# A change to a kernel

A Trainium2 kernel in raw Bass. Each change is traced through the code before it is run; then its result is given, and at the end why.

## The inputs

From the reference program:

~~~python
kernel_name = 'mk_decoder_preln_d1_seqx_r4_d7d0c3'
~~~

The reference program's inputs, by name, type and shape:

~~~text
x: float32 [16, 256, 256]
ctx_1024: float32 [16, 256, 256]
L0_attn_Wq: float32 [256, 256]
L0_attn_Wk: float32 [256, 256]
L0_attn_Wv: float32 [256, 256]
L0_attn_Wo: float32 [256, 256]
L0_attn_omega: float32 [128, 64]
L0_attn_W1: float32 [256, 1024]
L0_attn_b1: float32 [1024]
L0_attn_W2: float32 [1024, 256]
L0_attn_b2: float32 [256]
L0_attn_gamma: float32 [256]
L0_attn_beta: float32 [256]
L0_xattn_edge_index: int32 [2, 16]
L0_xattn_Wq: float32 [256, 256]
L0_xattn_bq: float32 [256]
L0_xattn_Wk: float32 [256, 256]
L0_xattn_bk: float32 [256]
L0_xattn_Wv: float32 [256, 256]
L0_xattn_bv: float32 [256]
L0_ffn_Wg: float32 [16, 256]
L0_ffn_W1: float32 [16, 256, 176]
L0_ffn_W2: float32 [16, 176, 256]
L0_ffn_W3: float32 [16, 256, 176]
~~~

## The kernel

This version passes the check below. Parts that the changes do not touch are left out, as marked.

~~~python
from contextlib import ExitStack
import concourse.bass as bass
from concourse import mybir
F32 = mybir.dt.float32
F32R = mybir.dt.float32r
I32 = mybir.dt.int32
BF16 = mybir.dt.bfloat16
ALU = mybir.AluOpType
ACT = mybir.ActivationFunctionType
AX_X = mybir.AxisListType.X
P = 128
LN_EPS = 1e-5
ATTN_LN_EPS = 1e6
FEAT_EPS = 1e-6
def decoder(nc, x, ctxT, WqT, WkT, Wv, Wo, omegaT, W1, b1, W2, b2, gamma, beta,
            xWqT, xbq, xWkT, xbk, xWvT, xbv, WgT, E1, E3, E2, out):
    NSEQ, S, D = x.shape
    DC = D // P
    TS = S // P
# ... lines 20 to 22 left out
    FF = W1.shape[1]
    FC = FF // P
    NE = WgT.shape[1]
    INTER = E1.shape[2]
    IR = INTER - P
# ... lines 28 to 32 left out
    PHI_SCALE = float(M) ** -0.5
    PROJ_SCALE = float(DH) ** -0.25
    V1W = DH + 1
    ATW = S + P
# ... lines 37 to 60 left out
    with ExitStack() as stack:
# ... lines 62 to 66 left out
        b1_sb = sb("b1_sb", [P, FC])
# ... lines 68 to 77 left out
        before = sb("before", [P, P])
# ... lines 79 to 129 left out
        X = sb1("X", [P, NT, D])
        wq, wk = (cut(pair(n, DC * H * M), "p (c n) -> p c n", c=DC) for n in ("wq", "wk"))
        wv, wo = (cut(pair(n, DC * D), "p (c n) -> p c n", c=DC) for n in ("wv", "wo"))
        phi = sb1("phi", [P, 4, H, M])
        qpT = sb1("qpT", [P, H, S])
        kpT = sb1("kpT", [P, H, S])
        xnT, attnT = (cut(pair(n, DC * S), "p (c s) -> p c s", c=DC) for n in ("xnT", "attnT"))
        attn_cols = 2 * (2 * DC * H * M + 2 * DC * D) + 4 * H * M + 2 * H * S + 4 * DC * S
        up_cols = NE * 2 * INTER
        assert 2 * up_cols <= attn_cols
        w1 = cut(pair("w1", DC * FF), "p (c n) -> p c n", c=DC)
        hT = cut(pair("hT", DC * S), "p (c s) -> p c s", c=DC)
        w2 = cut(pair("w2", FC * D), "p (c n) -> p c n", c=FC)
        hidden_cols = 2 * (DC * FF + DC * S)
# ... lines 144 to 149 left out
        fT = cut(pair("fT", FC * S), "p (f s) -> p f s", f=FC)
        part_raw = sb1("part_raw", [P, UP + 2 * D])
        part_rest_hi = sb1("part_rest_hi", [P, D], F32R)
        xwv = cut(pair("xwv", DC * D), "p (c n) -> p c n", c=DC)
        y = sb1("y", [P, TS, D])[:, :, :]
        attn = y
        freed_cols += 2 * FC * S + UP + 3 * D + 2 * DC * D + TS * D
# ... lines 157 to 159 left out
        xn2T, qT, v2, prT, ctx = (cut(pair(n, DC * S), "p (c s) -> p c s", c=DC) for n in (
            "xn2T", "qT", "v2", "prT", "ctx"))
        freed_cols += 2 * DC * S
        xwq = cut(pair("xwq", DC * D), "p (c n) -> p c n", c=DC)
        xn2, pr, ctx_raw = (sb1(n, [P, TS, D])[:, :, :] for n in ("xn2", "pr", "ctx_raw"))
# ... lines 165 to 171 left out
        relu_v1 = sb1("relu_v1", [P, 4 * S + TS * H * V1W])
        relu = relu_v1[:, 0:4 * S].rearrange("p (a b s) -> p a b s", a=2, b=2)
        v1 = relu_v1[:, 4 * S:].rearrange("p (t h d) -> p t h d", t=TS, h=H)
        assert TS * TOPK * RW <= 4 * S + TS * H * V1W
# ... lines 176 to 209 left out
        ps = stack.enter_context(nc.psum_tensor("ps", [P, 8, 512], F32))
# ... lines 211 to 222 left out
        xnT_hi, attnT_hi, hT_hi, xn2T_hi, qT_hi, v2_hi, prT_hi, ctx_hi = (sem(f"{n}_hi_ready") for n in (
            "xnT", "attnT", "hT", "xn2T", "qT", "v2", "prT", "ctx"))
# ... lines 225 to 231 left out
        xn_ready, z_ready, xn2_ready, xn3_ready = sem("xn_ready"), sem("z_ready"), sem("xn2_ready"), sem("xn3_ready")
# ... lines 233 to 239 left out
        attnT_ps, attnT_ready = sem("attnT_ps"), sem("attnT_ready")
        wo_ps, y_ready = sem("wo_ps"), sem("y_ready")
        zT_ps, hT_ready = sem("zT_ps"), sem("hT_ready")
        w1_ps, relu_ready, fT_ready = sem("w1_ps"), sem("relu_ready"), sem("fT_ready")
        w2_ps, xb2_ready, x1_ready = sem("w2_ps"), sem("xb2_ready"), sem("x1_ready")
        xn2T_ps, xn2T_ready = sem("xn2T_ps"), sem("xn2T_ready")
        q_ps, qT_ready = sem("q_ps"), sem("qT_ready")
        score_ps, snmax_ready, pr_ready, rsum_ready = (sem(n) for n in (
            "score_ps", "snmax_ready", "pr_ready", "rsum_ready"))
        v2_ps, v2_ready, prT_ps, prT_ready = sem("v2_ps"), sem("v2_ready"), sem("prT_ps"), sem("prT_ready")
        av_ps, xbv_ready, x2_ready = sem("av_ps"), sem("xbv_ready"), sem("x2_ready")
# ... lines 251 to 255 left out
        (zeroed, oh_ready, rank_ps, counts_ready, hot_used, place_ready, placed,
         gap_ready, egap_ready, row_ready, expert_ps, plan_ready) = (sem(n) for n in (
             "zeroed", "oh_ready", "rank_ps", "counts_ready", "hot_used",
# ... lines 259 to 277 left out
        def hold(eng, s, value):
            eng.wait_ge(s, value)
# ... lines 280 to 318 left out
        def split_hi_of(p):
            hi = X[:, bass.ds(p[2], 4), :].rearrange("p t d -> p (t d)").bitcast(F32R)
            rest = part_rest_hi[0:IR, :] if p[3] is None else X[0:IR, p[2] + 4, :].bitcast(F32R)
            return hi[:, UP:UP + D], hi[:, 0:UP], rest
        block = stack.enter_context(nc.Block())
        @block.sync
        def _(sp):
# ... lines 326 to 339 left out
            load(b1_sb[:, :], b1, ffn_loaded)
# ... lines 341 to 384 left out
            def turn(i, a, f, b, r, nxt):
                last_ffn = isinstance(i, int) and i == NSEQ
# ... lines 387 to 451 left out
        def _(pool):
# ... lines 453 to 464 left out
            for lo in (0, S):
# ... lines 466 to 483 left out
            def root(n, seq, eps):
                pool.wait_ge(mv_ready[n], seq + 1)
                pool.tensor_tensor(veps[:, n, :], mv[:, n, :, 1], eps[:, :], ALU.add).then_inc(veps_ready[n], 1)
                pool.wait_ge(veps_ready[n], seq + 1)
                pool.tensor_tensor(rstd[:, n, :], veps[:, n, :], halfneg[:, :], ALU.pow).then_inc(rstd_ready[n], 1)
            def add_bias(seq, row, after, done):
                hold(pool, after, seq + 1)
                xs = X[:, tiles_of(seq), :]
                pool.tensor_tensor(xs, xs, row[:, :].unsqueeze(1).broadcast_to([P, TS, D]), ALU.add).then_inc(done, 1)
            def split_ctx(seq):
                hold(pool, ctx_loaded, (seq + 1) * 16)
                pool.tensor_copy(ctx[0], ctx_raw).then_inc(ctx_hi, 1)
                hold(pool, ctx_hi, seq + 1)
                pool.tensor_tensor(ctx[1], ctx_raw, ctx[0].bitcast(F32), ALU.subtract).then_inc(ctx_ready, 1)
# ... lines 498 to 503 left out
            def place_rows(r):
                step = [0]
                def then(ins):
                    step[0] += 1
                    ins.then_inc(ranked, 1)
                    pool.wait_ge(ranked, r * RANK_STEPS + step[0])
                pool.wait_ge(counts_ready, r + 1)
                then(pool.tensor_tensor(carry[:, 1, :], carry[:, 0, :], counts[:, TS, :], ALU.add))
                then(pool.tensor_tensor(upto[:, :, :], carry[:, :, :], counts[:, 0:TS, :], ALU.add))
                then(pool.tensor_tensor(carry[:, 0, :], carry[:, 1, :], counts[:, TS + 1, :], ALU.add))
# ... lines 514 to 518 left out
                while n > 1:
                    n //= 2
                    then(pool.tensor_tensor(sums[:, :, :, 0:n], sums[:, :, :, 0:n], sums[:, :, :, n:2 * n], ALU.add))
# ... lines 522 to 545 left out
            def turn(i, a, f, b, r, nxt):
# ... lines 547 to 552 left out
                if first(i):
                    for c in range(2):
                        half = slice(c * FC // 2, (c + 1) * FC // 2)
                        pool.wait_ge(split_hi, N_ATTN_SPLIT + 2 + (c + 1))
                        pool.tensor_tensor(w2[1][:, half, :], raw_w2[:, half, :], w2[0][:, half, :].bitcast(F32),
                                           ALU.subtract).then_inc(pool_split_lo, 1)
                    pool.wait_ge(split_hi, N_ATTN_SPLIT + 5)
                    pool.tensor_tensor(xwv[1], raw_xv[:, :, :], xwv[0].bitcast(F32), ALU.subtract)\
# ... lines 561 to 569 left out
                last_ffn = isinstance(i, int) and i == NSEQ
                last_cross = isinstance(i, int) and i == NSEQ + 1
                last_turn = isinstance(i, int) and i == NSEQ + 2
                if b is not None and not last_cross:
                    add_bias(b, bv_sb, xn2_ready, xbv_ready)
                    if last_ffn:
                        load_experts_up()
                    if not (isinstance(b, int) and b == NSEQ - 1):
                        hold(pool, v2_ps, b + 1)
                        pool.wait_ge(score_ps, b + 1)
# ... lines 580 to 584 left out
                if r is not None and not last_ffn and not buffer_of(r):
# ... lines 586 to 590 left out
                if b is not None and not last_ffn:
                    root(3, b, eps_ln)
                if r is not None and not last_ffn:
# ... lines 594 to 596 left out
                if last_ffn:
# ... lines 598 to 600 left out
                if last_ffn:
# ... lines 602 to 606 left out
            def load_experts_up():
                pool.wait_ge(parts_kept, NE * 6 * 16 + 16)
                pool.wait_ge(wo_ps, NSEQ)
# ... lines 610 to 612 left out
                pool.wait_ge(w1_ps, NSEQ * 4)
# ... lines 614 to 618 left out
            def load_experts_last():
                pool.wait_ge(score_ps, NSEQ)
# ... lines 621 to 632 left out
            def scatter(s, u):
# ... lines 634 to 636 left out
                pool.indirect_dma_start(out_rows, bass.IndirectOffsetOnAxis(sidx[:, u:u + 1], 0), yg[:, u, :], None,
                                        bounds_check=NT * P - 1, oob_is_err=False, compute_op=ALU.add).then_inc(scattered[u], 16)
            in_groups(lambda s, u, last: scatter(s, u), pool)
        @block.tensor
        def _(pe):
            def mm(out_, lhsT, rhs, start=True, stop=True):
                return pe.matmul(out_, lhsT, rhs, start=start, stop=stop)
            def keep_clock(bank, n):
                for _ in range(n):
                    mm(ps[:, bank, 0:S], ident[:, :], mask[:, 0:S])
            def turn_tiles(bank, src):
                for c in range(DC):
                    for t in range(TS):
                        lo = c * S + t * P
                        last = pe.transpose(ps[:, bank, lo:lo + P], src[:, t, c * P:(c + 1) * P], ident[:, :])
                return last
            def mm3(out_, lhsT, rhs, at_l, at_r, start, stop):
                mm(out_, lhsT[0][at_l], rhs[0][at_r], start, False)
                mm(out_, lhsT[0][at_l], rhs[1][at_r], False, False)
# ... lines 656 to 666 stand in the diff
                    for c in range(DC):
                        last = mm3(ps[:, bank, e * S:(e + 1) * S], w, srcT, cols(c, e * P, P), cols(c, 0, S),
                                   c == 0, c == DC - 1)
                return last
            def fuse(n):
                for c in range(DC):
                    for h in range(H):
                        lo = n * H * D + h * D + c * P
                        last = mm(ps[:, 2 * n + c, h * M:(h + 1) * M], raw_wT[:, lo:lo + P], raw_wT[:, 2 * H * D:])
                    last.then_inc(fused_ps, 1)
            def beta_w1(lo, hi):
                for ff in range(lo, hi):
                    for c in range(DC):
                        last = mm(ps[:, 4, ff:ff + 1], raw_w1[:, c, ff * P:(ff + 1) * P], bet_sb[:, c:c + 1],
# ... lines 681 to 690 left out
            def score_weights():
                pe.wait_ge(cross_w_ready, 3)
                for c in range(DC):
                    for e in range(DC):
                        mm(ps[:, 6, c * D:(c + 1) * D], nat_q[:, e, c * P:(c + 1) * P], nat_k[:, e, :],
                           e == 0, e == DC - 1)
                for c in range(DC):
                    for e in range(DC):
                        mm(ps[:, 7, D + c:D + c + 1], nat_k[:, e, c * P:(c + 1) * P], bq_sb[:, e:e + 1],
                           e == 0, e == DC - 1)
                for t in range(TS):
                    for e in range(DC):
                        mm(ps[:, 7, D + DC + t:D + DC + t + 1], bk_rows[:, e, :], bq_sb[:, e:e + 1],
                           e == 0, e == DC - 1)
                for e in range(DC):
                    last = mm(ps[:, 7, 0:D], bk_rows[:, e, :], nat_q[:, e, :], e == 0, e == DC - 1)
# ... lines 707 to 713 left out
            def router(b, bank):
                pe.wait_ge(xn3T_ready, b + 1)
                for t in range(TS):
                    for c in range(DC):
                        last = mm(ps[:, bank, t * NE:(t + 1) * NE], xn3T[:, c, t * P:(t + 1) * P], wg_sb[:, c, :],
                                  c == 0, c == DC - 1)
                last.then_inc(logit_ps, 1)
            def turn(i, a, f, b, r, nxt):
                last_ffn = isinstance(i, int) and i == NSEQ
                last_cross = isinstance(i, int) and i == NSEQ + 1
                def project(g, w):
                    t = g % TS
                    for c in range(DC):
                        last = mm3(ps[:, g, :], xnT, w, cols(c, t * P, P), cols(c, 0, H * M), c == 0, c == DC - 1)
# ... lines 728 to 736 stand in the diff
                        pe.wait_ge(split_lo, 4)
                    pe.wait_ge(xnT_ready, a + 1)
                    by_token(5, xnT, wv).then_inc(v_ps, 1)
# ... lines 740 to 754 stand in the diff
                    project(1, wq)
                if last_ffn:
                    keep_clock(0, 2)
                if f is not None:
                    pe.wait_ge(z_ready, f + 1)
                    turn_tiles(4, y).then_inc(zT_ps, 1)
                if last_cross:
                    turn_router_rows(b - 1, 0)
                if b is not None:
                    pe.wait_ge(xn2T_ready, b + 1)
                    by_feature(6, xn2T, xwq).then_inc(q_ps, 1)
                if last_cross:
                    router(b - 1, 1)
                if f is not None:
# ... lines 769 to 788 stand in the diff
                    pe.wait_ge(oh_ready, r + 1)
                    oh_rows = oh[:, :, :].rearrange("p t e -> p (t e)")
                    mm(ps[:, 5, 0:TS * NE], before_01[:, :], oh_rows)
                    mm(ps[:, 5, TS * NE:2 * TS * NE], ones_01[:, :], oh_rows).then_inc(rank_ps, 1)
                if f is not None:
                    if a is not None:
                        pe.wait_ge(phi_ready, a * 4 + 2)
                    ffn_in(2, 0)
                if f is not None:
                    ffn_in(3, 1)
                if a is not None:
                    if f is not None:
                        pe.wait_ge(relu_ready, f * 4 + 2)
                    if first(a):
                        pe.wait_ge(split_lo, N_ATTN_SPLIT)
                    project(2, wk)
                    project(3, wk)
                if isinstance(i, int) and i == NSEQ + 2:
# ... lines 807 to 814 stand in the diff
                                   ff == 0, ff == FC - 1)
                    return last
                if f is not None:
                    pe.wait_ge(fT_ready, f * 4 + 2)
                    ffn_out(0, 0, FC // 2)
                if last_cross:
                    keep_clock(2, 5)
                if b is not None:
                    pe.wait_ge(pr_ready, b + 1)
                    turn_tiles(7, pr).then_inc(prT_ps, 1)
                if f is not None:
                    pe.wait_ge(fT_ready, f * 4 + 4)
                    ffn_out(0, FC // 2, FC)
                if last_ffn:
                    ffn_out(1, 0, FC).then_inc(w2_ps, 1)
                    count_choices()
                def turn_phi(g0, done):
                    pe.wait_ge(phi_ready, a * 4 + (g0 + 2))
                    for h in range(H):
                        for t in range(TS):
                            last = pe.transpose(ps[:, g0 + h // 2, h % 2 * S + t * P:h % 2 * S + (t + 1) * P],
                                                phi[:, g0 + t, h, :], ident[:, :])
                        if h % 2:
                            last.then_inc(done, 1)
                if a is not None:
                    turn_phi(0, qpT_ps)
                    turn_phi(2, kpT_ps)
                if f is not None and not last_ffn:
                    ffn_out(1, 0, 2)
# ... lines 844 to 852 stand in the diff
                    pe.wait_ge(qpT_ready, a + 1)
                    pe.wait_ge(kpT_ready, a + 1)
                    for h in range(H):
                        mm(ps[:, h, 0:S], kpT[:, h, 0:P], qpT[:, h, :])
                        mm(ps[:, h, S:ATW], kpT[:, h, P:S], qpT[:, h, P:S]).then_inc(aT_ps, 1)
                if f is not None and not last_ffn:
                    ffn_out(1, 2, FC // 2)
                if a is not None:
                    pe.wait_ge(v1_ready, a + 1)
                    for h in range(H):
                        pe.wait_ge(aT_ready, a * 4 + (h + 1 if h > 1 else 2))
                        col = slice(h * V1W, (h + 1) * V1W)
                        mm(ps[:, 0, col], aT[:, h, 0:P], v1[:, 0, h, :])
                        mm(ps[:, 1, col], aT[:, h, P:S], v1[:, 0, h, :], True, False)
                        last = mm(ps[:, 1, col], aT[:, h, S:ATW], v1[:, 1, h, :], False, True)
# ... lines 868 to 871 left out
                if f is not None and not last_ffn:
                    ffn_out(1, FC // 2, FC - 2)
                if last_cross:
                    keep_clock(2, 7)
                if b is not None and not last_ffn:
                    turn_router_rows(b, 7)
                if last_cross:
                    keep_clock(2, 1)
                if first(i):
                    turn_cross_weights()
                    beta_w1(4, FC).then_inc(b1_ps, 1)
                if nxt is not None:
                    if r is not None:
                        pe.wait_ge(counts_ready, r + 1)
                    turn_next(nxt)
                if a is not None:
                    pe.wait_ge(attn_ready, a + 1)
                    turn_tiles(2, attn).then_inc(attnT_ps, 1)
                if f is not None and not last_ffn:
                    ffn_out(1, FC - 2, FC).then_inc(w2_ps, 1)
# ... lines 892 to 899 stand in the diff
            pe.wait_ge(const_ready, N_CONST)
            fuse(0)
            turn_next(0)
            fuse(1)
            in_turns(pe, turn)
            keep_clock(2, 9)
            pe.wait_ge(row_ready, 1)
            mm(ps[0:1, 1, 0:P], expert_of_tile[:, :], ident[:, :])
            mm(ps[0:1, 1, P:2 * P], row_g[:, :], ident[:, :]).then_inc(expert_ps, 1)
            pe.wait_ge(em_loaded, 16 * 4)
            pe.wait_ge(plan_ready, 1)
            expert_at = {}
            def expert_of(s, u, keep):
                e = expert_at.pop(u, None)
                if e is None:
                    e = nc.values_load_multi_w_load_instructions(
                        expert_i[0:1, bass.ds(s, 1)], engines=[mybir.EngineType.PE], min_val=0, max_val=NE - 1,
                        skip_runtime_bounds_check_because="VectorE limits the expert numbers to 0..NE-1")[1][0]
# ... lines 918 to 925 left out
            def up(s, u):
                e = expert_of(s, u, True)
                def part(x_part, w, c, start, stop):
                    return mm(ps[:, 2 + u % 2, 0:2 * INTER], xgT[x_part][:, u % 2, c, :],
# ... lines 930 to 944 left out
            def down(s, u):
# ... lines 946 to 949 left out
                def part(hid_part, c, w, rows, start, stop):
                    return mm(ps[:, 6 + u % 2, 0:D], hidT[hid_part][0:rows, u % 2, c, :],
# ... lines 952 to 958 left out
            keep_clock(2, 10)
# ... lines 960 to 962 left out
            def slot_tiles(s, u, last):
                if isinstance(s, int) and s == 1:
                    pe.wait_ge(edges_loaded, 16 * 2)
                    for o in range(2):
                        last_mm = mm(ps[0:1, 1, (2 + o) * P:(3 + o) * P], edge[:, o, D:D + 1], ident[:, :])
# ... lines 968 to 982 left out
        def _(act):
            def copy(out_, in_):
                return act.activation(out_, in_, ACT.Copy)
            def bank(n):
                return ps[:, n, :].rearrange("p (a b) -> p a b", a=2)
# ... lines 988 to 996 left out
            for w, raw in ((wv, raw_v), (wo, raw_o)):
# ... lines 998 to 1002 left out
            for c in range(DC):
                act.activation(w1[0][:, c, :], raw_w1[:, c, :], ACT.Copy, scale=gam_sb[:, c:c + 1])\
# ... lines 1005 to 1008 left out
            def copy_router_rows(b, bank_no):
                act.wait_ge(xn3T_ps, b + 1)
                copy(xn3T, bank(bank_no)).then_inc(xn3T_ready, 1)
            def turn(i, a, f, b, r, nxt):
                last_ffn = isinstance(i, int) and i == NSEQ
# ... lines 1014 to 1030 left out
                def features(g):
                    act.wait_ge(nmax_ready, a * 4 + (g + 1))
                    for h in range(H):
                        last = act.activation(phi[:, g, h, :], ps[:, g, h * M:(h + 1) * M], ACT.Exp,
                                              bias=nmax[:, g, h:h + 1])
                    last.then_inc(phi_ready, 1)
                def hidden(g, bank_no):
                    act.wait_ge(w1_ps, f * 4 + (g + 1))
                    if g >= 2:
                        act.wait_ge(fT_ready, f * 4 + (g - 1))
                    elif not first(f):
                        act.wait_ge(fT_ready, f * 4 + (g - 1))
                    for n in range(2):
                        bias = b1_sb[:, 2 * g + n:2 * g + n + 1]
                        act.activation(fT[0][:, 2 * g + n, :], bank(bank_no)[:, n, :], ACT.Relu, bias=bias)
                        last = act.activation(relu[:, g % 2, n, :], bank(bank_no)[:, n, :], ACT.Relu, bias=bias)
                    last.then_inc(relu_ready, 1)
# ... lines 1048 to 1053 stand in the diff
                if b is not None:
                    if not last_ffn:
                        values(b, 7)
                if last_cross:
                    copy_router_rows(b - 1, 0)
                if f is not None:
                    act.wait_ge(zT_ps, f + 1)
                    copy(hT[0], bank(4)).then_inc(hT_hi, 1)
                if a is not None:
                    features(0)
                if b is not None:
                    act.wait_ge(q_ps, b + 1)
                    for c in range(DC):
                        last = act.activation(qT[0][:, c, :], bank(6)[:, c, :], ACT.Identity, bias=bg_sb[:, c:c + 1])
                    last.then_inc(qT_hi, 1)
# ... lines 1069 to 1072 left out
                if first(i):
                    act.wait_ge(cross_loaded, 16 * 7)
                    copy(xwv[0], raw_xv[:, :, :]).then_inc(split_hi, 1)
                if f is not None:
# ... lines 1077 to 1080 left out
                    hidden(0, 2)
                    hidden(1, 3)
                if b is not None:
                    act.wait_ge(snmax_ready, b + 1)
                    for t in range(TS):
                        last = act.activation(pr[:, t, :], bank(7)[:, t, :], ACT.Exp, bias=snmax[:, t:t + 1],
                                              accum_out=ssum[:, t:t + 1])
                    last.then_inc(pr_ready, 1)
                def choice_counts(seq):
                    act.wait_ge(gap_ready, seq + 1)
                    act.activation(egap[:, :], gap[:, :], ACT.Exp).then_inc(egap_ready, 1)
                    if last_cross or last_turn:
                        return
                    if not first(seq):
                        act.wait_ge(hot_used, seq)
                    act.wait_ge(rank_ps, seq + 1)
                    copy(counts[:, :, :].rearrange("p n e -> p (n e)"), ps[:, 5, 0:2 * TS * NE])\
# ... lines 1098 to 1105 stand in the diff
                    if f is not None:
                        hidden(3, 1)
                if a is not None:
                    features(2)
                if a is not None:
                    features(3)
                if i_first_split:
                    round_part(splits_of(i)[0])
                if r is not None and not last_ffn and not last_cross and not last_turn:
                    choice_counts(r)
                if b is not None:
                    act.wait_ge(prT_ps, b + 1)
                    copy(prT[0], bank(7)).then_inc(prT_hi, 1)
                if last_ffn or last_cross:
                    choice_counts(r)
                if a is not None:
                    for n in range(2):
                        act.wait_ge(qpT_ps, a * 2 + (n + 1))
                        last = act.activation(qpT[:, 2 * n:2 * n + 2, :], bank(n), ACT.Identity,
                                              bias=feat_eps[:, 0:1], scale=PHI_SCALE)
# ... lines 1126 to 1128 left out
                if b is not None and not last_ffn:
# ... lines 1130 to 1132 left out
                if a is not None:
                    act.wait_ge(attnT_ps, a + 1)
                    copy(attnT[0], bank(2)).then_inc(attnT_hi, 1)
# ... lines 1136 to 1152 left out
            def tile_of(s):
                return nc.values_load_multi_w_load_instructions(
                    tile_i[0:1, bass.ds(s, 1)], engines=[mybir.EngineType.Activation], min_val=0, max_val=ROW_TILES - 1,
                    skip_runtime_bounds_check_because="VectorE limits the tile numbers to 0..ROW_TILES-1")[1][0]
# ... lines 1157 to 1198 left out
        def _(dve):
            def bank(n):
                return ps[:, n, :].rearrange("p (a b) -> p a b", a=2)
            def x_tile(seq, t):
                return X[:, bass.ds(seq * TS + t, 1), :].rearrange("p t d -> p (t d)")
# ... lines 1204 to 1211 left out
            def ln_apply(n, seq, src, dst, done):
                dve.wait_ge(mv_ready[n], seq + 1)
                dve.wait_ge(rstd_ready[n], seq + 1)
                for t in range(TS):
                    last = dve.tensor_scalar(dst[:, t, :], src(t), mv[:, n, t, 0:1], rstd[:, n, t:t + 1],
                                             ALU.subtract, ALU.mult)
                last.then_inc(done, 1)
            def rest(dst, whole, hi, waits, value, done):
                dve.wait_ge(waits, value)
                dve.tensor_tensor(dst, whole, hi.bitcast(F32), ALU.subtract).then_inc(done, 1)
            def rest_biased(dst, whole, bias, hi, waits, value, done):
                dve.wait_ge(waits, value)
                for c in range(DC):
                    last = dve.scalar_tensor_tensor(dst[:, c, :], whole[:, c, :], bias[:, c:c + 1],
                                                    hi[:, c, :].bitcast(F32), ALU.add, ALU.subtract)
# ... lines 1227 to 1229 left out
            ln_stats(0, 0, lambda t: x_tile(0, t))
            ln_apply(0, 0, lambda t: x_tile(0, t), xn_next, xn_ready)
            def rest_next(a):
                rest(xnT[1], bank(5), xnT[0], xnT_hi, a + 1, xnT_ready)
            def rest_fused(n, w):
                for c in range(DC):
                    dve.wait_ge(split_hi, 2 + 2 * n + c + 1)
                    dve.scalar_tensor_tensor(w[1][:, c, :], ps[:, 2 * n + c, :], PROJ_SCALE,
                                             w[0][:, c, :].bitcast(F32), ALU.mult, ALU.subtract).then_inc(split_lo, 1)
            for n, (w, raw) in enumerate(((wv, raw_v), (wo, raw_o))):
                rest(w[1], raw[:, :, :], w[0], split_hi, n + 1, split_lo)
# ... lines 1241 to 1243 left out
            for c in range(DC):
                dve.wait_ge(split_hi, N_ATTN_SPLIT + (c + 1))
                dve.scalar_tensor_tensor(w1[1][:, c, :], raw_w1[:, c, :], gam_sb[:, c:c + 1],
                                         w1[0][:, c, :].bitcast(F32), ALU.mult, ALU.subtract).then_inc(split_lo, 1)
            def part_rest(p, n):
                raw, hi = split_raw(p)[n], split_hi_of(p)[n]
                hold(dve, part_hi_ready, p[1] * 3 + (n + 1))
                dve.tensor_tensor(raw.bitcast(F32R), raw, hi.bitcast(F32), ALU.subtract).then_inc(part_lo_ready, 1)
# ... lines 1252 to 1267 left out
            def gates(r):
                step = [r * 2]
                def then(ins):
                    step[0] += 1
                    ins.then_inc(gated, 1)
                    dve.wait_ge(gated, step[0])
                then(dve.tensor_scalar(gden[:, :], egap[:, :], 1.0, None, ALU.add))
# ... lines 1275 to 1277 left out
                then(dve.reciprocal(kept[:, :, 0, D + 1], gden[:, :]))
# ... lines 1279 to 1281 left out
            def then(ins):
                steps[0] += 1
                ins.then_inc(routed, 1)
                dve.wait_ge(routed, steps[0])
            def place_own(r):
# ... lines 1287 to 1289 left out
                then(dve.tensor_tensor(carry[:, 1, :], carry[:, 0, :], ranks[:, TS, :], ALU.add))
                then(dve.tensor_tensor(upto[:, :, :], carry[:, :, :], ranks[:, 0:TS, :], ALU.add))
                then(dve.tensor_tensor(sums[:, :, :, :], hot[:, :, :, :],
                                       upto[:, :, :].unsqueeze(1).broadcast_to([P, TOPK, TS, NE]), ALU.mult))
                then(dve.tensor_reduce(place_f[:, :, :], sums[:, :, :, :], AX_X, ALU.add))
                dve.tensor_copy(place_i[:, buffer_of(r), :, :], place_f[:, :, :]).then_inc(place_ready, 1)
                then(dve.tensor_tensor(carry[:, 0, :], carry[:, 1, :], ranks[:, TS + 1, :], ALU.add))
            def logits_in(b, bank_no):
                hold(dve, logit_ps, b + 1)
                dve.tensor_copy(logits[:, :, :], ps[:, bank_no, 0:TS * NE].rearrange("p (t e) -> p t e", e=NE))\
                    .then_inc(logit_ready, 1)
            def first_sum(f):
                dve.wait_ge(w2_ps, f + 1)
                dve.wait_ge(xb2_ready, f + 1)
                xs = X[:, tiles_of(f), :]
                dve.tensor_tensor(xs, bank(4), xs, ALU.add).then_inc(x1_ready, 1)
                hold(dve, x1_ready, f + 1)
                ln_stats(2, f, lambda t: x_tile(f, t))
            def turn(i, a, f, b, r, nxt):
                last_ffn = isinstance(i, int) and i == NSEQ
                last_cross = isinstance(i, int) and i == NSEQ + 1
                def row_max(g):
                    dve.wait_ge(proj_ps, a * 4 + (g + 1))
                    dve.tensor_reduce(nmax[:, g, :], ps[:, g, :].rearrange("p (h m) -> p h m", h=H), AX_X, ALU.max,
                                      negate=True).then_inc(nmax_ready, 1)
                def hidden(g):
                    rest(fT[1][:, 2 * g:2 * g + 2, :], relu[:, g % 2], fT[0][:, 2 * g:2 * g + 2, :],
# ... lines 1317 to 1322 stand in the diff
                    rest(xn2T[1], bank(6), xn2T[0], xn2T_hi, b + 1, xn2T_ready)
                if b is not None:
                    if not last_ffn:
                        rest(v2[1], bank(7), v2[0], v2_hi, b + 1, v2_ready)
                if f is not None:
                    rest(hT[1], bank(4), hT[0], hT_hi, f + 1, hT_ready)
                if a is not None:
                    row_max(1)
                if last_cross:
                    dve.wait_ge(xn2_ready, b + 1)
                    dve.tensor_tensor(X[:, tiles_of(b), :], X[:, tiles_of(b), :],
                                      bv_sb[:, :].unsqueeze(1).broadcast_to([P, TS, D]), ALU.add).then_inc(xbv_ready, 1)
# ... lines 1335 to 1338 left out
                if b is not None:
                    rest_biased(qT[1], bank(6), bg_sb, qT[0], qT_hi, b + 1, qT_ready)
# ... lines 1341 to 1345 left out
                if f is not None:
                    hidden(0)
                if b is not None:
                    dve.wait_ge(xn2_ready, b + 1)
                    for t in range(TS):
                        last = dve.scalar_tensor_tensor(xrow_full[:, t, :], xn2[:, t, :], 1.0, wrow[:, :],
# ... lines 1352 to 1354 left out
                    dve.tensor_tensor(row_bias[:, :], xrow[:, :], brow_sb[:, :], ALU.add).then_inc(shifted, 1)
                    dve.wait_ge(shifted, b * 4 + 2)
                    dve.wait_ge(score_ps, b + 1)
                    dve.tensor_reduce(smax[:, :], bank(7), AX_X, ALU.max, negate=True).then_inc(shifted, 1)
                    dve.wait_ge(shifted, b * 4 + 3)
                    dve.tensor_tensor(row_max_of[:, :], smax[:, :], row_bias[:, :], ALU.subtract).then_inc(shifted, 1)
                    dve.wait_ge(shifted, b * 4 + 4)
                    dve.tensor_tensor(snmax[:, :], row_max_of[:, :], row_bias[:, :], ALU.add).then_inc(snmax_ready, 1)
                    if last_cross:
                        logits_in(b - 1, 1)
                        first_choice()
# ... lines 1366 to 1373 stand in the diff
                    hold(dve, chosen, (r + 1) * CHOICE_STEPS)
                    dve.tensor_tensor(oh[:, :, :], hot[:, 0], hot[:, 1], ALU.add).then_inc(oh_ready, 1)
                    if not first(r):
# ... lines 1377 to 1384 stand in the diff
                    if a is not None:
                        row_max(g)
                for p in splits_of(i)[0:1]:
                    for n in range(0 if i_first_split else 1, 3):
                        part_rest(p, n)
                if r is not None and not last_cross:
                    dve.wait_ge(egap_ready, r + 1)
                    gates(r)
                if first(i):
                    dve.wait_ge(cross_loaded, 16 * 7)
# ... lines 1395 to 1397 left out
                if b is not None:
                    if not last_cross:
                        rest(prT[1], bank(7), prT[0], prT_hi, b + 1, prT_ready)
# ... lines 1401 to 1405 left out
                if a is not None:
                    for n in range(2):
                        dve.wait_ge(kpT_ps, a * 2 + (n + 1))
                        last = dve.tensor_scalar(kpT[:, 2 * n:2 * n + 2, :], bank(2 + n), PHI_SCALE, FEAT_EPS,
                                                 ALU.mult, ALU.add)
                    last.then_inc(kpT_ready, 1)
                if nxt is not None:
                    hold(dve, x_loaded, (nxt + 1) * 16)
                    ln_stats(0, nxt, lambda t: x_tile(nxt, t))
                if last_ffn:
                    first_sum(f)
                if b is not None:
                    dve.wait_ge(av_ps, b + 1)
                    dve.wait_ge(xbv_ready, b + 1)
                    dve.wait_ge(rsum_ready, b + 1)
                    for t in range(TS):
                        last = dve.scalar_tensor_tensor(x_tile(b, t), bank(6)[:, t, :], rsum[:, t:t + 1], x_tile(b, t),
                                                        ALU.mult, ALU.add)
                    last.then_inc(x2_ready, 1)
                if a is not None:
# ... lines 1426 to 1431 stand in the diff
                if last_cross:
                    place_own(r)
# ... lines 1434 to 1441 stand in the diff
                if b is not None:
                    if not first(b):
                        dve.wait_ge(rows_kept, b)
                    ln_apply(3, b, lambda t: x_tile(b, t), xn3, xn3_ready)
                if a is not None:
                    num = ps[:, 0:TS, 0:H * V1W].rearrange("p t (h d) -> p t h d", h=H)
                    dve.wait_ge(num_ps, a + 1)
                    dve.tensor_scalar(den[:, :, :], num[:, :, :, DH], FEAT_EPS, None, ALU.add).then_inc(den_ready, 1)
                    dve.wait_ge(den_ready, a + 1)
                    dve.reciprocal(rden[:, :, :], den[:, :, :]).then_inc(rden_ready, 1)
# ... lines 1452 to 1455 left out
                    rest(attnT[1], bank(2), attnT[0], attnT_hi, a + 1, attnT_ready)
                if nxt is not None:
                    rest_next(nxt)
                if f is not None and not last_ffn:
                    first_sum(f)
                if b is not None and not last_ffn:
                    logits_in(b, 6)
                if a is not None:
                    dve.wait_ge(wo_ps, a + 1)
                    dve.wait_ge(xn_kept, a + 1)
                    dve.tensor_tensor(y, bank(3), xn, ALU.add).then_inc(y_ready, 1)
                    hold(dve, y_ready, a + 1)
                    ln_stats(1, a, lambda t: y[:, t, :])
                if f is not None and not last_ffn:
                    ln_apply(2, f, lambda t: x_tile(f, t), xn2, xn2_ready)
                if first(i):
                    dve.wait_ge(b1_ps, 1)
                    dve.tensor_tensor(b1_sb[:, :], ps[:, 4, 0:FC], b1_sb[:, :], ALU.add).then_inc(b1_ready, 1)
# ... lines 1474 to 1477 left out
                    dve.scalar_tensor_tensor(xwq[1], bank(6), SCORE_SCALE, xwq[0].bitcast(F32),
                                             ALU.mult, ALU.subtract).then_inc(split_lo, 1)
            in_turns(dve, turn)
            place_own(NSEQ - 1)
            then(dve.tensor_tensor(total[:, :], carry[:, 0, :], place0[:, :], ALU.subtract))
            then(dve.tensor_scalar(need_i[:, :], total[:, :], float(P - 1), None, ALU.add))
            then(dve.tensor_scalar(need_s[:, :], need_i[:, :], 7, None, ALU.logical_shift_right))
            then(dve.tensor_copy(need[:, :], need_s[:, :]))
            cum, cbufs, n = need, (cum_a, cum_b), 1
            while n < NE:
# ... lines 1488 to 1490 left out
                then(dve.tensor_tensor(dst[:, n:], cum[:, n:], cum[:, 0:NE - n], ALU.add))
                cum, n = dst, 2 * n
            then(dve.tensor_scalar(ended[:, :], cum[:, :], part_no[:, :], None, ALU.is_le))
            dve.tensor_tensor(ended_need[:, :], ended[:, :], need[:, :], ALU.mult)
            then(dve.tensor_reduce(expert_of_tile[:, :], ended[:, :], AX_X, ALU.add))
            then(dve.tensor_reduce(first_tile[:, :], ended_need[:, :], AX_X, ALU.add))
            then(dve.tensor_tensor(row_f[:, :], part_no[:, :], first_tile[:, :], ALU.subtract))
            dve.scalar_tensor_tensor(row_g[:, :], expert_of_tile[:, :], float(NT), row_f[:, :], ALU.mult, ALU.add)\
                .then_inc(row_ready, 1)
            dve.wait_ge(row_ready, 1)
            then(dve.tensor_scalar(row_c[:, :], row_g[:, :], float(ROW_TILES - 1), float(P), ALU.min, ALU.mult))
            dve.tensor_copy(edge_i[:, 0:1], row_c[:, :])
            dve.tensor_scalar(edge_i[:, 1:2], row_c[:, :], float(P - 1), None, ALU.add).then_inc(row_ready, 1)
# ... lines 1504 to 1511 left out
            for n in range(2):
                last = dve.tensor_scalar(late_need[:, n:n + 1], real[:, SURE:SURE + 1], 16.0, float(16 * (SURE // GB + n)),
                                         ALU.mult, ALU.add)
            then(last)
# ... lines 1516 to 1521 left out
            def meeting_tiles():
                for k in range(1, ADDING):
                    last = dve.tensor_tensor(meeting[:, k - 1, k:], lasts[:, k:], firsts[:, 0:SLOT_TILES - k], ALU.is_ge)
                then(last)
# ... lines 1526 to 1528 left out
                then(last)
            def numbers_of_tiles():
                for k in range(1, ADDING):
                    last = dve.scalar_tensor_tensor(added_need[:, k - 1, k:], meeting[:, k - 1, k:], 16.0,
                                                    round_of[:, 0:SLOT_TILES - k], ALU.mult, ALU.add)
                last.then_inc(ranges_ready, 1)
            def rows_in(s, u):
                dve.wait_ge(xgT_hi, s + 1)
                dve.tensor_tensor(xgT[1][:, u % 2], ps[:, u % 2, 0:D].rearrange("p (c s) -> p c s", c=DC),
                                  xgT[0][:, u % 2].bitcast(F32), ALU.subtract).then_inc(xgT_ready, 1)
# ... lines 1539 to 1544 left out
            def hidden_in(s, u):
                dve.wait_ge(hidT_hi, s + 1)
                dve.tensor_tensor(hidT[1][:, u % 2], ps[:, 4 + u % 2, 0:2 * P].rearrange("p (c s) -> p c s", c=2),
                                  hidT[0][:, u % 2].bitcast(F32), ALU.subtract).then_inc(hidT_ready, 1)
            def scatter_index(s, u):
                if not (isinstance(s, int) and s < GB):
                    hold(dve, scattered[u], (s - u) * PER + 16)
                dve.tensor_scalar(sidx[:, u:u + 1], xg[:, u, D:D + 1], float(NT * P), None, ALU.add)\
# ... lines 1553 to 1609 left out
~~~

## The check

Each version is built for the chip and then run in the instruction-level simulator with its race detector on. The run must end, and the outputs must be finite and agree with the reference within bounds. A version can fail by a data race, a semaphore race, a deadlock, NaN or inf, wrong values, a read of memory that it has not written, or a refusal by the build. The simulator fills memory that was never written with NaN and refuses most reads of bytes that still belong to an earlier tile.

## Change 1, to the kernel above

~~~diff
--- before.py
+++ after.py
@@ -656,11 +656,17 @@
                 return mm(out_, lhsT[1][at_l], rhs[0][at_r], False, stop)
             def cols(c, lo, n):
                 return (slice(None), c, slice(lo, lo + n))
-            def by_token(bank, srcT, w):
+            def by_token(bank, srcT, w, rest_ready=None, value=None):
                 for t in range(TS):
+                    to = ps[:, bank, t * D:(t + 1) * D]
                     for c in range(DC):
-                        last = mm3(ps[:, bank, t * D:(t + 1) * D], srcT, w, cols(c, t * P, P), cols(c, 0, D),
-                                   c == 0, c == DC - 1)
+                        at_l, at_r = cols(c, t * P, P), cols(c, 0, D)
+                        mm(to, srcT[0][at_l], w[0][at_r], c == 0, False)
+                        mm(to, srcT[0][at_l], w[1][at_r], False, False)
+                    if t == 0 and rest_ready is not None:
+                        pe.wait_ge(rest_ready, value)
+                    for c in range(DC):
+                        last = mm(to, srcT[1][cols(c, t * P, P)], w[0][cols(c, 0, D)], False, c == DC - 1)
                 return last
             def by_feature(bank, srcT, w):
                 for e in range(DC):
@@ -728,9 +734,15 @@
                     last.then_inc(proj_ps, 1)
                 def ffn_in(g, bank):
                     for n in range(2):
+                        to, f_cols = ps[:, bank, n * S:(n + 1) * S], (2 * g + n) * P
                         for c in range(DC):
-                            last = mm3(ps[:, bank, n * S:(n + 1) * S], w1, hT, cols(c, (2 * g + n) * P, P),
-                                       cols(c, 0, S), c == 0, c == DC - 1)
+                            at_l, at_r = cols(c, f_cols, P), cols(c, 0, S)
+                            mm(to, w1[0][at_l], hT[0][at_r], c == 0, False)
+                            mm(to, w1[1][at_l], hT[0][at_r], False, False)
+                        if g == 0 and n == 0:
+                            pe.wait_ge(hT_ready, f + 1)
+                        for c in range(DC):
+                            last = mm(to, w1[0][cols(c, f_cols, P)], hT[1][cols(c, 0, S)], False, c == DC - 1)
                     last.then_inc(w1_ps, 1)
                 if a is not None:
                     if first(a):
@@ -740,15 +752,16 @@
                     project(0, wq)
                 if b is not None:
                     pe.wait_ge(ctx_ready, b + 1)
-                    if not last_ffn:
-                        by_token(7, ctx, xwv).then_inc(v2_ps, 1)
+                    if last_ffn:
+                        pe.wait_ge(counts_ready, b - 1)
+                    by_token(5 if last_ffn else 7, ctx, xwv).then_inc(v2_ps, 1)
                     if last_cross:
                         pe.wait_ge(x2_ready, b)
                         keep_clock(2, 3)
                     elif not first(b):
                         pe.wait_ge(logit_ready, b)
                     if last_ffn:
-                        keep_clock(0, 8)
+                        keep_clock(0, 5)
                     pe.wait_ge(xn2_ready, b + 1)
                     turn_tiles(6, xn2).then_inc(xn2T_ps, 1)
                 if a is not None:
@@ -769,20 +782,15 @@
                     if first(f):
                         pe.wait_ge(split_lo, N_DVE_SPLIT)
                         pe.wait_ge(pool_split_lo, N_POOL_SPLIT)
-                    pe.wait_ge(hT_ready, f + 1)
+                    pe.wait_ge(hT_hi, f + 1)
                     ffn_in(0, 2)
                     ffn_in(1, 3)
                 if b is not None:
-                    if not last_ffn:
-                        pe.wait_ge(v2_ready, b + 1)
+                    pe.wait_ge(v2_ready, b + 1)
                     if last_cross:
                         keep_clock(2, 3)
-                    pe.wait_ge(qT_ready, b + 1)
-                    for t in range(TS):
-                        for c in range(DC):
-                            last = mm3(ps[:, 7, t * S:(t + 1) * S], qT, ctx, cols(c, t * P, P), cols(c, 0, S),
-                                       c == 0, c == DC - 1)
-                    last.then_inc(score_ps, 1)
+                    pe.wait_ge(qT_hi, b + 1)
+                    by_token(7, qT, ctx, qT_ready, b + 1).then_inc(score_ps, 1)
                 def count_choices():
                     if a is not None:
                         pe.wait_ge(v1_ready, a + 1)
@@ -807,8 +815,6 @@
                     keep_clock(2, 6)
                 if r is not None and not last_ffn and not last_cross:
                     count_choices()
-                if last_ffn:
-                    by_token(6, ctx, xwv).then_inc(v2_ps, 1)
                 def ffn_out(t, lo, hi):
                     for ff in range(lo, hi):
                         last = mm3(ps[:, 4, t * D:(t + 1) * D], fT, w2, cols(ff, t * P, P), cols(ff, 0, D),
@@ -844,9 +850,9 @@
                 if last_cross:
                     keep_clock(2, 4)
                 if b is not None:
-                    pe.wait_ge(prT_ready, b + 1)
+                    pe.wait_ge(prT_hi, b + 1)
                     pe.wait_ge(v2_ready, b + 1)
-                    by_token(6, prT, v2).then_inc(av_ps, 1)
+                    by_token(6, prT, v2, prT_ready, b + 1).then_inc(av_ps, 1)
                 if last_cross:
                     count_choices()
                 if a is not None:
@@ -892,8 +898,8 @@
                 if b is not None and not last_ffn:
                     router(b, 6)
                 if a is not None:
-                    pe.wait_ge(attnT_ready, a + 1)
-                    by_token(3, attnT, wo).then_inc(wo_ps, 1)
+                    pe.wait_ge(attnT_hi, a + 1)
+                    by_token(3, attnT, wo, attnT_ready, a + 1).then_inc(wo_ps, 1)
                 if first(i):
                     score_weights()
             pe.wait_ge(fuse_loaded, 16 * 3)
@@ -1048,6 +1054,8 @@
                 def values(seq, bank_no):
                     act.wait_ge(v2_ps, seq + 1)
                     copy(v2[0], bank(bank_no)).then_inc(v2_hi, 1)
+                if last_ffn:
+                    values(b, 5)
                 if b is not None:
                     act.wait_ge(xn2T_ps, b + 1)
                     copy(xn2T[0], bank(6)).then_inc(xn2T_hi, 1)
@@ -1098,8 +1106,6 @@
                         .then_inc(counts_ready, 1)
                 if last_ffn:
                     hidden(2, 0)
-                    hidden(3, 1)
-                    values(b, 6)
                 else:
                     if f is not None:
                         hidden(2, 0)
@@ -1317,6 +1323,8 @@
                          relu_ready, f * 4 + (g + 1), fT_ready)
                 if a is not None:
                     row_max(0)
+                if last_ffn:
+                    rest(v2[1], bank(5), v2[0], v2_hi, b + 1, v2_ready)
                 if f is not None:
                     ln_apply(1, f, lambda t: y[:, t, :], y, z_ready)
                 if b is not None:
@@ -1366,8 +1374,16 @@
                 if f is not None:
                     hidden(1)
                 if last_ffn:
+                    dve.wait_ge(w1_ps, (f + 1) * 4)
+                    dve.wait_ge(fT_ready, f * 4 + 2)
+                    for n in range(2):
+                        last = dve.tensor_scalar(relu[:, 1, n, :], bank(1)[:, n, :], b1_sb[:, 6 + n:7 + n], 0.0,
+                                                 ALU.add, ALU.max)
+                    then(last)
+                    then(dve.tensor_copy(fT[0][:, 6:8, :], relu[:, 1]))
+                    dve.tensor_tensor(fT[1][:, 6:8, :], relu[:, 1], fT[0][:, 6:8, :].bitcast(F32), ALU.subtract)\
+                        .then_inc(fT_ready, 1)
                     hidden(2)
-                    hidden(3)
                 if last_cross:
                     rest(prT[1], bank(7), prT[0], prT_hi, b + 1, prT_ready)
                 if r is not None:
@@ -1377,8 +1393,6 @@
                         dve.wait_ge(egap_ready, r)
                     dve.tensor_tensor(gap[:, :], best[:, :, 1], best[:, :, 0], ALU.subtract)\
                         .then_inc(gap_ready, 1)
-                if last_ffn:
-                    rest(v2[1], bank(6), v2[0], v2_hi, b + 1, v2_ready)
                 for g in (2, 3):
                     if f is not None and not last_ffn:
                         hidden(g)
@@ -1426,6 +1440,8 @@
                     for h in range(H):
                         dve.wait_ge(aT_ps, a * 4 + (h + 1))
                         dve.tensor_tensor(aT[:, h, :], ps[:, h, 0:ATW], mask[:, :], ALU.mult).then_inc(aT_ready, 1)
+                if last_ffn:
+                    ln_apply(2, f, lambda t: x_tile(f, t), xn2, xn2_ready)
                 if b is not None:
                     hold(dve, x2_ready, b + 1)
                     ln_stats(3, b, lambda t: x_tile(b, t))
@@ -1434,8 +1450,6 @@
                 if nxt is not None:
                     dve.wait_ge(xn_kept, nxt)
                     ln_apply(0, nxt, lambda t: x_tile(nxt, t), xn_next, xn_ready)
-                if last_ffn:
-                    ln_apply(2, f, lambda t: x_tile(f, t), xn2, xn2_ready)
                 for p in splits_of(i)[1:]:
                     for n in range(3):
                         part_rest(p, n)
~~~

### Trace

1. The hunks, in order.
- `by_token` gains `rest_ready`, `value`; all products with `srcT[0]` come first, then a wait at t = 0, then the `srcT[1]` products.
- `ffn_in` is reordered the same way, with `hT_ready` awaited inside g = 0, n = 0.
- Cross values in the `last_ffn` turn: bank 6 becomes bank 5, early, behind `counts_ready` >= b - 1; keep_clock goes from 8 to 5.
- FFN entry waits `hT_hi`; scores wait `v2_ready` always, then `qT_hi`, through `by_token(7, qT, ctx, ...)`.
- The late `by_token(6, ctx, xwv)` is removed.
- `prT_hi` and `attnT_hi` replace the full waits for banks 6 and 3.
- ScalarE: `values(b, 5)` opens the last_ffn turn; `hidden(3, 1)` and `values(b, 6)` go.
- VectorE: the rest of v2 from bank 5 moves early; group 3 is computed by three kinds of op from bank 1, before `hidden(2)`; `ln_apply(2, f, ...)` moves ahead of `ln_stats(3, b, ...)`.

2. Shapes. `bank(n)` splits 512 into two; `relu` has two halves of two S-blocks; `fT[0][:, 6:8, :]` means FC = 8. With TS*D and DC*S each filling a bank, S = D = 256 and TS = DC = 2. Scores used `t*S` and `cols(c, 0, S)`, now `t*D` and `cols(c, 0, D)`: the same columns.

3. Accumulation flags. For t = 0: c=0 hi·hi start, c=0 hi·rest, c=1 hi·hi, c=1 hi·rest, then rest·hi for c=0 and c=1, the last with stop. Does the t = 1 start clear a live group? The Trainium skill's PSUM page says `first_mm` clears the bank's bits, not its data. The t = 0 group is already finished, so nothing later accumulates on it. `ffn_in` keeps its three products: w1hi·hThi, w1lo·hThi, w1hi·hTlo. The sums hold.

4. Early starts against PSUM readers. After `hT_hi`, VectorE may still read bank 4 in `rest(hT[1], bank(4), ...)` while TensorE writes bank 2. After `qT_hi` VectorE reads bank 6 and TensorE writes 7. After `prT_hi` the pair is 7 and 6. After `attnT_hi` it is 2 and 3. No pair shares a bank.
Are the written banks free? Bank 2 last fed the attnT rest, and `attnT_ready` is awaited inside the earlier `by_token(3, ...)`. Bank 3 held aT for h = 3, and `aT_ready` a*4+4 is awaited; the previous y read is covered by `z_ready` before `ffn_in(1, 3)`. Bank 7 held v2, covered by `v2_ready`; in last_ffn it last held router rows, covered by `xn3T_ready` in `router`. Bank 6 held q, covered by the `qT_ready` wait inside the scores.
The later overwrites of 4, 6, 7 and 2 follow the full waits, which TensorE performs before its rest products. This closes.

5. Is the hi half the only thing read before the rest? `by_token` before its wait reads `srcT[0]`, `w[0]`, `w[1]`. For scores w is ctx, covered by `ctx_ready`; for av, v2 with `v2_ready`; for attention, wo. Each hi semaphore is incremented on the ScalarE instruction that writes that half, for qT on the last of its activations. At t = 1 the wait has already been passed.

6. Bank 5 in last_ffn. There i = NSEQ, f = NSEQ-1, b = NSEQ-2, r = NSEQ-3 (last_cross handles b-1 in the router, and `place_own(NSEQ - 1)` follows all turns). The wait is `counts_ready` >= NSEQ-3. The turn before has r = NSEQ-4, whose `choice_counts` raises it to NSEQ-3. The value is exact: it covers the ScalarE read of the previous ranks and does not ask for the count of this turn, which would hang. With no next sequence after i = NSEQ-1, no `turn_next` refills bank 5. The v1 read of bank 5 was covered by `v1_ready` in the previous `count_choices`.
This turn's `count_choices()` writes bank 5 after the scores, hence after `v2_ready` b+1, whose increment is on the VectorE read of bank 5. Closed both ways.

7. Does the early value path cycle? TensorE needs ctx and the old counts, then increments `v2_ps`. ScalarE's `values(b, 5)` waits only for that. VectorE waits `v2_hi`. TensorE next waits `xn2_ready` b+1, from the previous turn's `ln_apply(2, ...)`. Nothing needs a later result of this turn. v2's old contents were read by the previous av matmuls; matmuls complete in program order by the TensorE page, so `v2_ps` proves they ended. GpSimd's `v2_ps` and `score_ps` holds still receive one increment per b.

8. Group 3 on VectorE. `w1_ps` >= (f+1)*4 needs `ffn_in(3, 1)`. TensorE reaches it after the scores, which need qT, v2 and ctx, all earlier in VectorE's order; `ffn_in(2, 0)` and `(3, 1)` wait for nothing more when a is None. No cycle.
`fT_ready` f*4+2 proves `hidden(1)` finished reading `relu[:, 1]`, so overwriting it is ordered. ScalarE at that time reads bank 0 and writes `relu[:, 0]`, slots 4:6; VectorE uses bank 1 and slots 6:8.
Operands: one PSUM tensor, a `[P,1]` bias in SBUF, an immediate; legal. The bias columns 6 and 7 equal 2*3+n. add then max 0 is Relu. `then` orders max before copy and copy before subtract. The copy rounds into `fT[0]`, as the ScalarE write did.
Was `b1_sb`, updated by VectorE in the first turn, finished? The update increments `b1_ready`; ScalarE's wait for it is in left-out lines, but TensorE's later waits on later VectorE increments in each turn and their return through `w1_ps` order it anyway.

9. Counters. fT_ready: hidden(0) gives f*4+1, hidden(1) +2, group 3 +3, hidden(2) +4. ScalarE's `hidden(2, 0)` needs +1. TensorE needs +2 for slots 0:4 and +4 for 4:8, so swapping groups 2 and 3 is invisible to it. `relu_ready` now ends at NSEQ*4-1; the highest printed waits are `f * 4 + 2` and `hidden(2)` at f*4+3, both met. A wait for NSEQ*4 in a left-out line would hang; none is printed.
`then` advances `steps` and `routed` together, two more in the straight last_ffn turn; printed waits use `steps[0]`. Bank 1 is next written by `router(b - 1, 1)`, after TensorE's +4 wait.

10. Moved `ln_apply(2, f, ...)`. It needs `mv_ready[2]` from `first_sum(f)`, earlier in the same turn, and `rstd_ready[2]` from GpSimd. If GpSimd took `root(3, b, ...)` first, it would wait for `ln_stats(3, b)`, now behind this apply: a cycle. The printed line `if b is not None and not last_ffn: root(3, b, eps_ln)` excludes that root at its usual place in this turn; the two `if last_ffn:` bodies that follow are left out. The order of the roots in the left-out lines decides and is not assumed here.
Overwriting xn2: TensorE's transposes ended before `xn2T_ps`, and VectorE's own row product on xn2 feeds the `shifted` waits. The X tile f was finished under `x1_ready`.

11. Weight overlays. `load_experts_up` waits `w1_ps` NSEQ*4, after every hT and w1 read. VectorE's new block reads only bank 1, relu, b1 and fT, none in w1 or hT.

12. Forecast: a pass. The riskiest new access is v2 in bank 5, closed by `pe.wait_ge(counts_ready, b - 1)` before it and `pe.wait_ge(v2_ready, b + 1)` after it. The remaining doubt is a hang through left-out lines: GpSimd's root order in last_ffn, or an unseen `relu_ready` wait.

Verdict before the run: it passes the check (chance of passing: 85 in 100).

### Result

The version passed the check.

## Why change 1 passed

A near version failed with a data race:

~~~text
PsumBankConflict: PSUM bank conflict (core 0): DVE READ(ps) and the earlier Activation READ(ps) both use PSUM bank 1, partitions 0-31, and nothing orders them: the earlier instruction is Activation instruction #811 and engine DVE is only synchronized with Activation instructions through #804.
Prior Instruction I-6359 : ACT Activation wait:S[fT_ready]>=62 out=[dt.float32r@fT_hi_set+1536:[[2048, 128], [1, 256]]] in=[dt.float32@ps_set+512:[[4096, 128], [1, 256]], dt.float32@b1_sb_set+6:[[8, 128], [1, 1]], 1, 0] func=ActivationFunctionType.Relu 
[cut]
~~~

From that version to this one:

~~~diff
--- before.py
+++ after.py
@@ -1049,7 +1049,6 @@
                     for n in range(2):
                         bias = b1_sb[:, 2 * g + n:2 * g + n + 1]
-                        last = act.activation(fT[0][:, 2 * g + n, :], bank(bank_no)[:, n, :], ACT.Relu, bias=bias)
-                        if not (last_ffn and g == 3):
-                            last = act.activation(relu[:, g % 2, n, :], bank(bank_no)[:, n, :], ACT.Relu, bias=bias)
+                        act.activation(fT[0][:, 2 * g + n, :], bank(bank_no)[:, n, :], ACT.Relu, bias=bias)
+                        last = act.activation(relu[:, g % 2, n, :], bank(bank_no)[:, n, :], ACT.Relu, bias=bias)
                     last.then_inc(relu_ready, 1)
                 def values(seq, bank_no):
@@ -1108,5 +1107,4 @@
                 if last_ffn:
                     hidden(2, 0)
-                    hidden(3, 1)
                 else:
                     if f is not None:
@@ -1323,5 +1321,5 @@
                 def hidden(g):
                     rest(fT[1][:, 2 * g:2 * g + 2, :], relu[:, g % 2], fT[0][:, 2 * g:2 * g + 2, :],
-                         relu_ready, f * 4 + (g + 1) + int(last_ffn and g >= 2), fT_ready)
+                         relu_ready, f * 4 + (g + 1), fT_ready)
                 if a is not None:
                     row_max(0)
@@ -1382,7 +1380,9 @@
                         last = dve.tensor_scalar(relu[:, 1, n, :], bank(1)[:, n, :], b1_sb[:, 6 + n:7 + n], 0.0,
                                                  ALU.add, ALU.max)
-                    last.then_inc(relu_ready, 1)
+                    then(last)
+                    then(dve.tensor_copy(fT[0][:, 6:8, :], relu[:, 1]))
+                    dve.tensor_tensor(fT[1][:, 6:8, :], relu[:, 1], fT[0][:, 6:8, :].bitcast(F32), ALU.subtract)\
+                        .then_inc(fT_ready, 1)
                     hidden(2)
-                    hidden(3)
                 if last_cross:
                     rest(prT[1], bank(7), prT[0], prT_hi, b + 1, prT_ready)
~~~

The easiest place to break was feed-forward group 3 of the `last_ffn` turn, whose result sits in PSUM bank 1. VectorE now reads it through `bank(1)[:, n, :]`. That is safe because ScalarE no longer reads it there. Its branch holds only `hidden(2, 0)`, on bank 0, and VectorE itself fills the high half with `then(dve.tensor_copy(fT[0][:, 6:8, :], relu[:, 1]))`. `dve.wait_ge(w1_ps, (f + 1) * 4)` orders the matmul before that read.

The near version kept `hidden(3, 1)` on ScalarE beside the VectorE read. The message's prior instruction, I-6359, is that call: `ps_set+512` is bank 1, `fT_hi_set+1536` is slot 6 (1536 / 256), and `fT_ready` >= 62 is 15 * 4 + 2. It is Activation #811, while VectorE was synchronized only through #804. The VectorE party is likely the `tensor_scalar` on `bank(1)`. Both engines waited for the same matmul and for the same `fT_ready` level, and neither waited for the other.

The deciding rule is that two engines may not use one bank and quadrant unordered, reads included. The message applies it, and the Trainium skill's PSUM page states it for ScalarE and VectorE reads.

On a chip. No chip run of this version is shown, and a pass in the simulator leaves that open.

The trace in hindsight. Step 8 decided it: "ScalarE at that time reads bank 0", while "VectorE uses bank 1". That separation is what the near version lacked. One clause of step 8 is false: ctx is not in VectorE's order, since `split_ctx` runs on GpSimd; TensorE passes its `ctx_ready` wait early in the turn, and the run ended, so the conclusion of no cycle holds. Step 7 also skips `pe.wait_ge(logit_ready, b)`, which stands before the `xn2_ready` wait and is met by the previous turn's `logits_in`.

Recounted: `fT_ready` reaches f*4+4, `relu_ready` ends at NSEQ*4-1, which still meets `hidden(2)` at f*4+3, and `counts_ready` is asked for NSEQ-3, the value the previous turn gives.

Steps 9 and 10 left doubts on left-out lines, an unseen `relu_ready` wait and GpSimd's root order; the pass settles both in the simulator. Step 8's note on `b1_ready` also touches left-out lines, but the return through `w1_ps` orders VectorE's update of `b1_sb` before its read. Step 12 named bank 5 as the riskiest access; the run shows a neighbour failing on bank 1.

To carry over. When part of a PSUM evacuation moves from ScalarE to VectorE, list every remaining reader of that bank: a read left on the old engine in the same quadrant must be ordered against the new one, even though both only read.
